# A change to a kernel

A Trainium2 kernel in raw Bass. Each change is traced through the code before it is run; then its result is given, and at the end why.

## The inputs

The reference program's inputs, by name, type and shape:

~~~text
x: float32 [3125, 256]
src: int32 [50000]
dst: int32 [50000]
edge_type_8: int32 [50000]
L0_gnn_W: float32 [8, 256, 256]
L0_gnn_W_root: float32 [256, 256]
L0_gnn_bias: float32 [256]
L0_ffn_Wr: float32 [256, 8]
L0_ffn_br: float32 [8]
L0_ffn_ln_g: float32 [8, 256]
L0_ffn_ln_b: float32 [8, 256]
L0_ffn_W1: float32 [8, 256, 1024]
L0_ffn_b1: float32 [8, 1024]
L0_ffn_W2: float32 [8, 1024, 256]
L0_ffn_b2: float32 [8, 256]
~~~

## The kernel

This version passes the check below. Parts that the changes do not touch are left out, as marked.

~~~python
from contextlib import ExitStack
import concourse.bass as bass
from concourse import mybir
P = 128
F32, F16 = mybir.dt.float32, mybir.dt.float16
I32, U32 = mybir.dt.int32, mybir.dt.uint32
ALU = mybir.AluOpType
ACT = mybir.ActivationFunctionType
AX = mybir.AxisListType
ENG = mybir.EngineType
ds = bass.ds
W_SCALE = 64.0
# ... lines 13 to 16 left out
def wait_from_first(eng, sem, value):
    if not (isinstance(value, int) and value <= 0):
        eng.wait_ge(sem, value)
def build(nc, a, out):
    N, D = a["x"].shape
    E = a["src"].shape[0]
    R = a["L0_gnn_W"].shape[0]
    NX = a["L0_ffn_Wr"].shape[1]
    H = a["L0_ffn_W1"].shape[2]
    NT = ceil_div(N, P)
    LAST = N - (NT - 1) * P
    ET = ceil_div(E, P)
    EC = ceil_div(ET, P)
    KC = D // P
    HC = H // P
    UNROLL = 8
    PAIRS = ET + NT - 1
    PW = ceil_div(PAIRS, UNROLL) * UNROLL
    DUMMY = NT
    ST = (2 * N) // P + NX
    assert PW <= 512 and ST % 2 == 0 and KC == 2 and NT % 2 == 1 and D == 256
    x, src, dst, typ = a["x"], a["src"], a["dst"], a["edge_type_8"]
    y_table = nc.dram_tensor("y_table", (N * R, D), F32).ap()
    counts = nc.dram_tensor("counts", (ET * P,), F32).ap()
    xn_table = nc.dram_tensor("xn_table", (NT * P, D), F32).ap()
    with ExitStack() as whole:
        def sem(name):
            return whole.enter_context(nc.semaphore(name))
        def sb(name, shape, dt, ctx=whole):
            return ctx.enter_context(nc.sbuf_tensor(name, shape, dt))
# ... lines 47 to 51 left out
        ones = sb("ones", [P, P], F32)
# ... lines 53 to 60 left out
        consts_ready, steps = sem("consts_ready"), sem("dve_steps")
# ... lines 62 to 66 left out
        def inverse_of_root(dve, result, root, value):
            link(dve, nc.vector.reciprocal(result[:], root[:]))
            link(dve, nc.vector.tensor_tensor(result[:], result[:], value[:], ALU.mult))
            link(dve, nc.vector.tensor_tensor(root[:], root[:], result[:], ALU.add))
            link(dve, nc.vector.tensor_scalar(root[:], root[:], 0.5, None, ALU.mult))
# ... lines 72 to 78 stand in the diff
            RD = (R + 1) * D
            X_GROUPS = ((0, 2), (2, 6), (6, 14), (14, NT))
            MID = 2047.0
            assert N <= 4096 and PAIRS < 2048
# ... lines 83 to 85 left out
            FULL_L = E // ET
            TAIL_L = E - FULL_L * ET
            xs = sb("xs", [P, NT, D], F32, s2)
            wg32 = sb("wg32", [P, KC, RD], F32, s2)
            wgh = sb("wgh", [P, KC, RD], F16, s2)
            wgl = sb("wgl", [P, KC, RD], F16, s2)
            bias_row = sb("bias_row", [P, D], F32, s2)
            raw = sb("raw", [2 * KC * NX + HC * NX, P], F32, s2)
            xt = sb("xt", [P, 2, 2, KC * P], F16, s2)
            ystage = sb("ystage", [P, 2, R, D], F32, s2)
# ... lines 96 to 99 left out
            rstd = [sb(f"rstd{g}", [P, b - f], F32, s2) for g, (f, b) in enumerate(X_GROUPS)]
            shift = [sb(f"shift1{g}", [P, b - f], F32, s2) for g, (f, b) in enumerate(X_GROUPS)]
# ... lines 102 to 108 stand in the diff
            before_end = sb("before_end", [P, EC, PW], F16, s2)
            iota_pair = sb("iota_pair", [P, PW], F32, s2)
            tile_no = sb("tile_no", [P, EC], F32, s2)
            iota_rel = sb("iota_rel", [P, R], F32, s2)
            first_i, last_i, last_s = (sb(n, [P, EC], I32, s2) for n in ("first_i", "last_i", "last_s"))
            last_m, first, last, span, totals, carry, begin, end, is_last, beyond, begin_v, end_v, offset = (
                sb(n, [P, EC], F32, s2) for n in (
                    "last_m", "first", "last", "span", "totals", "carry", "begin", "end", "is_last", "beyond",
                    "begin_v", "end_v", "offset"))
            blk_f, blk_raw, rel_from, cnt_one = (sb(n, [P, PW], F32, s2) for n in ("blk_f", "blk_raw", "rel_from", "cnt_one"))
            run_dst_i = sb("run_dst_i", [P, ET], I32, s2)
            run_typ_i = sb("run_typ_i", [P, ET], I32, s2)
            run_dst, run_typ, at_first, at_last = (sb(n, [P, ET], F32, s2) for n in ("run_dst", "run_typ", "at_first", "at_last"))
            same = sb("same", [P, ET + 1], F32, s2)
            type_hot = sb("type_hot", [P, R, ET], F32, s2)
            ahead = sb("ahead", [P, R, ET], F32, s2)
            behind = wg32[:].rearrange("p c n -> p (c n)")[:, 0:R * ET].rearrange("p (r e) -> p r e", r=R)
            edge_diag = sb("edge_diag", [P, 2, P], F32, s2)
            from_left, from_right = sb("from_left", [P, P], F32, s2), sb("from_right", [P, P], F32, s2)
            head_cnt, tail_cnt = sb("head_cnt", [P, R], F32, s2), sb("tail_cnt", [P, R], F32, s2)
            carried = sb("carried", [P, 2, R], F32, s2)
            run_cnt = sb("run_cnt", [P, ET], F32, s2)
# ... lines 131 to 133 left out
            p_edge = ps("p_edge", s2)
# ... lines 135 to 144 left out
            par_turned, par_kept = sem("par_turned"), sem("par_kept")
            spans_ready, prefix_made, prefix_kept = sem("spans_ready"), sem("prefix_made"), sem("prefix_kept")
# ... lines 147 to 152 stand in the diff
            run_cnt_ready, counts_stored, counts_loaded = sem("run_cnt_ready"), sem("counts_stored"), sem("counts_loaded")
            cnt_split, cnt_made = sem("cnt_split"), sem("cnt_made")
            bias_loaded = sem("bias_loaded")
            y_rows = y_table[0:(NT - 1) * P * R, :].rearrange("(t p r) d -> t p (r d)", p=P, r=R)
            y_last = y_table[(NT - 1) * P * R:N * R, :].rearrange("(p r) d -> p (r d)", r=R)
# ... lines 158 to 163 left out
            with nc.Block() as block:
                @block.sync
                def _(sp):
                    def load_x(g):
                        f, b = X_GROUPS[g]
                        full = min(b, NT - 1)
                        sp.dma_start(xs[:, f:full, :], x[f * P:full * P, :].rearrange("(t p) d -> p t d", p=P)
                                     ).then_inc(x_loaded[g], 16)
                        if b == NT:
                            sp.dma_start(xs[0:LAST, NT - 1, :], x[(NT - 1) * P:N, :]).then_inc(x_loaded[g], 16)
                    def load_runs():
                        for t, i in ((run_dst_i, dst), (run_typ_i, typ)):
                            sp.dma_start(t[0:FULL_L, :], i[0:FULL_L * ET].rearrange("(p e) -> p e", e=ET)).then_inc(runs_loaded, 16)
                            sp.dma_start(t[FULL_L:FULL_L + 1, 0:TAIL_L], i[FULL_L * ET:E].rearrange("(p e) -> p e", p=1)
                                         ).then_inc(runs_loaded, 16)
                    def bounce_counts():
                        sp.wait_ge(run_cnt_ready, 1)
                        sp.dma_start(counts.rearrange("(p e) -> p e", e=ET), run_cnt[:]).then_inc(counts_stored, 16)
                        sp.wait_ge(counts_stored, 16)
# ... lines 183 to 195 left out
                    sp.wait_ge(pads_set, 7)
# ... lines 197 to 204 left out
                    for t in range(NT - 1):
                        for evicted, h in ((y_left, 0), (y_right, 1)):
                            sp.wait_ge(evicted, 2 * t + 2)
# ... lines 208 to 216 left out
                    for q in range(NY):
                        sp.wait_ge((y_left, y_right)[q // 2], 2 * (NT - 1) + q % 2 + 1)
                        sp.dma_start(y_last[:, 2 * q * D:2 * (q + 1) * D],
                                     ystage[0:LAST, (NT - 1) % 2, 2 * q:2 * (q + 1), :].rearrange("p r d -> p (r d)")
                                     ).then_inc(y_stored[(NT - 1) % 2], 16)
                    sp.wait_ge(y_stored[0], 32 * (NT // 2) + 16 * NY)
                    sp.wait_ge(y_stored[1], 32 * (NT // 2))
                @block.gpsimd
                def _(pool):
                    imp = dict(allow_small_or_imprecise_dtypes=True)
                    pool.memset(ones[:], 1.0).then_inc(ident_base, 1)
# ... lines 228 to 233 stand in the diff
                    pool.memset(typ_i[:, EC - 1, :], 0).then_inc(pads_set, 1)
                    pool.memset(cnt_f[:, EC - 1, :], 0.0).then_inc(pads_set, 1)
                    pool.memset(run_dst_i[:], -1).then_inc(pads_set, 1)
                    pool.memset(run_typ_i[:], 0).then_inc(pads_set, 1)
                    pool.iota(iota_row[:], [[1, P]], base=0, channel_multiplier=0, **imp).then_inc(consts_ready, 1)
                    pool.iota(iota_col[:], [[P, NT]], base=0, channel_multiplier=1, **imp).then_inc(consts_ready, 1)
                    pool.iota(iota_pair[:], [[1, PW]], base=0, channel_multiplier=0, **imp).then_inc(consts_ready, 1)
                    pool.iota(iota_rel[:], [[1, R]], base=0, channel_multiplier=0, **imp).then_inc(consts_ready, 1)
                    pool.iota(tile_no[:], [[P, EC]], base=0, channel_multiplier=1, **imp).then_inc(consts_ready, 1)
                    pool.affine_select(out=lower[:], in_=ones[:], compare_op=ALU.is_gt, fill=0.0,
                                       base=0, pattern=[[1, P]], channel_multiplier=-1).then_inc(consts_ready, 1)
                    pool.affine_select(out=upper[:], in_=ones[:], compare_op=ALU.is_gt, fill=0.0,
                                       base=0, pattern=[[-1, P]], channel_multiplier=1).then_inc(consts_ready, 1)
                @block.tensor
                def _(pe):
                    nr = raw.shape[0]
                    def turn(t):
                        pe.wait_ge(xn_made, t + 1)
                        for c in range(KC):
                            mm = pe.transpose(p_turn[t % 2][:, c * P:(c + 1) * P], xs[:, t, c * P:(c + 1) * P], ident[:])
                        mm.then_inc(turned, 1)
                    def product(t, q):
# ... lines 256 to 264 left out
                        for n, (xp, wp, c) in enumerate(terms):
                            mm = pe.matmul(o, xt[:, t % 2, xp, c * P:(c + 1) * P], wp[:, c, piece(q)],
                                           start=(n == 0), stop=(n == len(terms) - 1))
                        mm.then_inc(y_made if q < NY else root_made, 1)
                    def pair_columns(parts, made):
                        for k, values in enumerate(parts):
                            for c in range(EC):
# ... lines 272 to 278 stand in the diff
                        for q in range(NY + 1):
# ... lines 280 to 289 stand in the diff
                            pair_columns((off_h,), off_made)
                        if t == 10:
                            pe.wait_ge(blk_kept, 1)
# ... lines 293 to 306 stand in the diff
                                      ).then_inc(carried_made, 1)
                        if t == 18:
                            pe.wait_ge(carried_kept, 1)
                            pe.wait_ge(params_loaded, 48)
                            pe.transpose(p_edge[:, 0:nr], raw[:], ident[0:nr, 0:nr]).then_inc(par_turned, 1)
                        if t == 22:
                            pe.wait_ge(par_kept, 1)
                            pe.wait_ge(cnt_split, 1)
                            pair_columns((cnt_hi, cnt_lo), cnt_made)
                @block.scalar
                def _(act):
# ... lines 318 to 365 left out
                def _(dve):
# ... lines 367 to 400 left out
                    def find_spans():
# ... lines 402 to 408 left out
                        link(dve, V.tensor_reduce(last_m[:], dst_h[:], AX.X, ALU.max))
                        link(dve, V.tensor_scalar(last_i[:], last_m[:], MID, None, ALU.add))
# ... lines 411 to 414 left out
                    def find_begins():
                        dve.wait_ge(prefix_made, 1)
                        V.memset(carry[:, 0:1], 0.0)
                        link(dve, V.tensor_copy(totals[:], p_edge[:, EC:2 * EC]))
                        for c in range(1, EC):
                            link(dve, V.tensor_tensor(carry[:, c:c + 1], carry[:, c - 1:c], totals[:, c - 1:c], ALU.add))
                        ins = V.tensor_tensor(begin[:], p_edge[:, 0:EC], carry[:], ALU.add)
                        ins.then_inc(prefix_kept, 1)
                        dve.wait_ge(prefix_kept, 1)
                        V.tensor_tensor(begin_v[:], begin[:], beyond[:], ALU.add)
                        V.tensor_tensor(offset[:], first[:], begin[:], ALU.subtract)
                        link(dve, V.tensor_tensor(end[:], begin[:], span[:], ALU.add))
# ... lines 427 to 432 stand in the diff
                        link(dve, ins)
                        for c in range(EC):
                            V.scalar_tensor_tensor(pair_hot[:, c, :], iota_pair[:], begin_v[:, c:c + 1],
                                                   before_end[:, c, :], ALU.is_ge, ALU.mult).then_inc(hot_ready, 1)
                    def keep_blocks():
                        dve.wait_ge(off_made, 1)
                        V.tensor_tensor(blk_raw[:], p_edge[:, 0:PW], iota_pair[:], ALU.add).then_inc(blk_kept, 1)
# ... lines 440 to 442 left out
                    def keep_dst():
                        dve.wait_ge(dst_made, 1)
                        link(dve, V.tensor_scalar(rel_from[:], blk_f[:], -float(P), MID, ALU.mult, ALU.add))
# ... lines 446 to 452 stand in the diff
                        V.memset(same[:, ET:ET + 1], 0.0)
                        V.tensor_copy(run_typ[:], run_typ_i[:])
                        link(dve, V.tensor_copy(run_dst[:], run_dst_i[:]))
                        V.tensor_tensor(same[:, 1:ET], run_dst[:, 1:ET], run_dst[:, 0:ET - 1], ALU.is_equal)
                        V.tensor_scalar(at_first[:], run_dst[:], run_dst[:, 0:1], None, ALU.is_equal)
                        V.tensor_scalar(at_last[:], run_dst[:], run_dst[:, ET - 1:ET], None, ALU.is_equal)
                        V.tensor_scalar(edge_diag[:, 0, :], ident[:], run_dst[:, 0:1], None, ALU.mult)
                        link(dve, V.tensor_scalar(edge_diag[:, 1, :], ident[:], run_dst[:, ET - 1:ET], None, ALU.mult))
                        V.engine_nop().then_inc(diag_ready, 1)
                    def type_hots():
                        link(dve, V.tensor_tensor(type_hot[:], run_typ[:].unsqueeze(1).to_broadcast([P, R, ET]),
                                                  iota_rel[:].unsqueeze(2).to_broadcast([P, R, ET]), ALU.is_equal))
                    def count_ahead(types):
                        for r in types:
                            ins = V.tensor_tensor_scan(ahead[:, r, :], same[:, 0:ET], type_hot[:, r, :], 0.0, ALU.mult, ALU.add)
# ... lines 468 to 477 left out
                    def carry_masks():
                        dve.wait_ge(ends_made, 1)
                        V.scalar_tensor_tensor(from_left[:], p_edge[:, 0:P], run_dst[:, ET - 1:ET], lower[:], ALU.is_equal, ALU.mult)
                        link(dve, V.scalar_tensor_tensor(from_right[:], p_edge[:, P:2 * P], run_dst[:, 0:1], upper[:],
                                                         ALU.is_equal, ALU.mult))
                        V.engine_nop().then_inc(masks_ready, 1)
                    def keep_carried():
                        dve.wait_ge(carried_made, 1)
                        V.tensor_copy(carried[:].rearrange("p a r -> p (a r)"), p_edge[:, 0:2 * R]).then_inc(carried_kept, 1)
# ... lines 487 to 501 left out
                    def weights():
                        dve.wait_ge(cnt_made, 1)
                        link(dve, V.tensor_scalar(cnt_one[:], p_edge[:, 0:PW], 1.0, None, ALU.max))
                        V.reciprocal(weight[:], cnt_one[:])
                    def keep_params():
                        dve.wait_ge(par_turned, 1)
                        V.tensor_copy(params[:], p_edge[:, 0:params.shape[1]]).then_inc(par_kept, 1)
                    V.memset(acc[:, NT, :], 0.0)
                    statistics(0)
                    shifts(0)
                    turned_lo(0)
# ... lines 513 to 519 stand in the diff
                        wait_from_first(dve, y_stored[t % 2], 32 * (t // 2))
                        evict(t, 2)
                        evict(t, 3)
# ... lines 523 to 526 left out
                        if t == 1:
                            find_spans()
                        if t == 2:
# ... lines 530 to 544 stand in the diff
                            count_ahead(range(0, 2))
                        if t == 9:
                            keep_blocks()
# ... lines 548 to 550 left out
                        if t == 11:
                            keep_dst()
                            count_ahead(range(7, R))
                            count_behind(range(0, 1))
# ... lines 555 to 561 stand in the diff
                            ends_counts()
                        if t == 16:
                            keep_carried()
# ... lines 565 to 576 left out
                        if t == 23:
                            weights()
        w1h = sb("w1h", [P, KC * NX, H], F16)
# ... lines 580 to 586 stand in the diff
            PIECES = 4 * KC * NX
            LO_FROM, LO_EVERY = 6, 5
            gathered = sb("gathered", [P, RING, D], F32, s3)
            hot_w = sb("hot_w", [P, HOTS, P], F32, s3)
            wstage = [sb(f"wstage{k}", [P, HALF_H], F32, s3) for k in range(2)]
            p_sum = [ps(f"p_sum{k}", s3) for k in range(SUMS)]
            rows_in = [sem(f"edge_rows_in{u}") for u in range(UNITS)]
# ... lines 594 to 600 stand in the diff
            def w_part(n, part):
                i, half = n // 2 % (KC * NX), n % 2
                if n < PIECES // 2:
                    return (w1h, w1l)[part][:, i, half * HALF_H:(half + 1) * HALF_H]
                return w2[:, i, half * HC // 4:(half + 1) * HC // 4, part, :]
            def staged(n):
                return wstage[n % 2][:] if n < PIECES // 2 else wstage[n % 2][:].rearrange("p (q d) -> p q d", d=D)
# ... lines 608 to 644 stand in the diff
                    V = nc.vector
                    def weigh(p):
                        wait_from_first(dve, summed, p - HOTS + 1)
                        V.tensor_scalar(hot_w[:, p % HOTS, :], iota_row[:], dst_rel[:, p:p + 1], weight[:, p:p + 1],
                                        ALU.is_equal, ALU.mult).then_inc(hots_weighed, 1)
                    def blocks_of(p):
                        return nc.values_load_multi_w_load_instructions(
                            blk[0:1, p:p + UNROLL], engines=(ENG.DVE,), min_val=0, max_val=DUMMY,
                            skip_runtime_bounds_check_because="clamped to DUMMY on chip")[1]
                    def add(p, no):
                        dve.wait_ge(summed, p + 1)
                        wait_from_first(dve, added, p)
                        here = acc[:, ds(no, 1), :].rearrange("p a d -> p (a d)")
                        V.tensor_tensor(here, p_sum[p % SUMS][:, 0:D], here, ALU.add).then_inc(added, 1)
                    def weight_lo(n):
                        dve.wait_ge(w_hi, n + 1)
                        V.scalar_tensor_tensor(w_part(n, 1), staged(n), W_SCALE, w_part(n, 0),
                                               ALU.mult, ALU.subtract).then_inc(w_lo, 1)
                    for p in range(AHEAD):
                        weigh(p)
                    for p in range(PAIRS):
                        if p % UNROLL == 0:
                            nos = blocks_of(p)
                        add(p, nos[p % UNROLL])
                        if p + AHEAD < PAIRS:
                            weigh(p + AHEAD)
                        n, off = divmod(p - LO_FROM, LO_EVERY)
                        if off == 0 and 0 <= n < PIECES:
                            weight_lo(n)
# ... lines 674 to 685 left out
        with ExitStack() as s4:
# ... lines 687 to 704 left out
            with nc.Block() as block:
                @block.sync
                def _(sp):
                    def load(g):
                        par = g % 2
                        if g == NG - 1:
                            sp.dma_start(x_in[:, par, 0:TG - 1, :], row_group(g * TG, TG - 1, x)).then_inc(x_in_loaded[par], 16)
                            sp.dma_start(x_in[0:LAST, par, TG - 1, :], x[(NT - 1) * P:N, :]).then_inc(x_in_loaded[par], 16)
                        else:
                            sp.dma_start(x_in[:, par, :, :], row_group(g * TG, TG, x)).then_inc(x_in_loaded[par], 16)
                    load(0)
                    load(1)
                    sp.dma_start(b2_rows[:], a["L0_ffn_b2"].partition_broadcast(P)).then_inc(b2_loaded, 16)
                    for g in range(NG + 1):
                        if g < NG:
                            sp.wait_ge(x1_ready, g + 1)
                            if g + 2 < NG:
                                load(g + 2)
                            sp.dma_start(row_group(g * TG, TG, out), acc[:, g * TG:(g + 1) * TG, :]).then_inc(x1_stored, 16)
                        if g > 0:
                            sp.wait_ge(xn_ready, g)
                            sp.dma_start(row_group((g - 1) * TG, TG, xn_table), xn[:]).then_inc(xn_stored, 16)
                    sp.dma_start(out[NT * P:N + P, :], acc[0:N + P - NT * P, NT, :]).then_inc(x1_stored, 16)
                @block.vector
                def _(dve):
# ... lines 730 to 767 left out
                def _(act):
                    EARLY = 2
                    def keep(g, t):
                        act.wait_ge(turned, TG * g + (t + 1))
                        if t < 2:
                            wait_from_first(act, tile_logit, TG * g)
                        else:
                            act.wait_ge(tile_logit, TG * g + (t - 1))
                        nc.scalar.activation(xr_t[:, t % 2, :], p_turn[t % 2][:, 0:D], ACT.Copy).then_inc(kept, 1)
                    for g in range(NG + 1):
                        act.wait_ge(var_ready, g + 1)
                        nc.scalar.activation(std[:], var_eps[:], ACT.Sqrt).then_inc(root_ready, 1)
                        if g > 0:
                            for t in range(EARLY, TG):
                                keep(g - 1, t)
                        if g == NG:
                            break
                        act.wait_ge(shift_ready, g + 1)
                        for t in range(TG):
                            nc.scalar.activation(xr[:, g % 2, t, :], acc[:, g * TG + t, :], ACT.Identity, bias=shift[:, t:t + 1],
                                                 scale=rstd[:, 0, t:t + 1], accum_out=total[:, t:t + 1]).then_inc(xr_ready, 1)
                        for t in range(TG):
                            act.wait_ge(xr_ready, TG * g + (t + 1))
                            wait_from_first(act, squared_steps, TG * g + t)
                            nc.scalar.activation(squared, xr[:, g % 2, t, :], ACT.Square,
                                                 accum_out=squares[:, t:t + 1]).then_inc(squared_steps, 1)
                            if t < EARLY:
                                keep(g, t)
                @block.tensor
                def _(pe):
                    pe.wait_ge(rows_loaded, 32)
                    for g in range(NG):
                        def turn(t):
                            pe.wait_ge(xr_ready, TG * g + (t + 1))
                            if t < 2:
                                wait_from_first(pe, kept, TG * g)
                            else:
                                pe.wait_ge(kept, TG * g + (t - 1))
                            for c in range(KC):
                                mm = pe.transpose(p_turn[t % 2][:, c * P:(c + 1) * P], xr[:, g % 2, t, c * P:(c + 1) * P], ident[:])
                            mm.then_inc(turned, 1)
                        wait_from_first(pe, logit_kept, g - 1)
                        turn(0)
                        for t in range(TG):
                            if t + 1 < TG:
                                turn(t + 1)
                            pe.wait_ge(kept, TG * g + (t + 1))
                            for c in range(KC):
                                mm = pe.matmul(p_logit[g % 2][:, t * NX:(t + 1) * NX], xr_t[:, t % 2, c * P:(c + 1) * P],
                                               wr[:, c, :], start=(c == 0), stop=(c == KC - 1))
                            mm.then_inc(tile_logit, 1)
        with ExitStack() as s4b:
# ... lines 820 to 829 left out
            fill, tiles_f, begin_e, end_e, base_e = (arr(n, [NX]) for n in ("fill", "tiles_f", "begin_e", "end_e", "base_e"))
# ... lines 831 to 843 left out
            with nc.Block() as block:
                @block.sync
                def _(sp):
                    sp.wait_ge(x1_stored, 16 * (NG + 1))
                    sp.wait_ge(xn_stored, 16 * NG)
                @block.gpsimd
                def _(pool):
                    imp = dict(allow_small_or_imprecise_dtypes=True)
                    pool.iota(iota_e[:], [[1, NX]], base=0, channel_multiplier=0, **imp).then_inc(iotas_ready, 1)
                    pool.iota(iota_slot[:], [[1, ST]], base=0, channel_multiplier=0, **imp).then_inc(iotas_ready, 1)
                    pool.iota(trash[:], [[0, 1]], base=N + 1, channel_multiplier=1, **imp).then_inc(iotas_ready, 1)
                    for u in range(2 * NG):
                        k, tiles = u % 2, slice(u // 2 * TG, (u // 2 + 1) * TG)
                        pool.wait_ge(tile_hots, u + 1)
                        pool.tensor_tensor(tile_vals[:, k, :, 0, :], tile_hot[:, k, :, :],
                                           tok1[:, tiles].unsqueeze(2).to_broadcast([P, TG, ST]),
                                           ALU.mult).then_inc(token_vals, 1)
                @block.scalar
                def _(act):
                    act.wait_ge(gap_ready, 1)
                    nc.scalar.activation(ratio[:], gap[:], ACT.Exp).then_inc(ratio_ready, 1)
                @block.tensor
                def _(pe):
                    pe.wait_ge(chosen_ready, 1)
                    flat = chosen[:].rearrange("p t e -> p (t e)")
                    pe.matmul(p_rank[:, 0:NT * NX], lower[:], flat, start=True, stop=True)
                    pe.matmul(p_tot[:, 0:NT * NX], ones[:], flat, start=True, stop=True).then_inc(ranks_ready, 1)
                    for u in range(2 * NG):
                        pe.wait_ge(token_vals, u + 1)
                        pe.wait_ge(weight_vals, u + 1)
                        for t in range(TG):
                            mm = pe.matmul(p_slot[:, 0:2 * ST], row_hot[:, u % 2, t, :],
                                           tile_vals[:, u % 2, t, :, :].rearrange("p a s -> p (a s)"),
                                           start=(u + t == 0), stop=(u == 2 * NG - 1 and t == TG - 1))
                        mm.then_inc(vals_used, 1)
                @block.vector
                def _(dve):
# ... lines 881 to 937 left out
                    for u in range(2 * NG):
                        k, tiles = u % 2, slice(u // 2 * TG, (u // 2 + 1) * TG)
                        wait_from_first(dve, vals_used, u - 1)
                        V.tensor_tensor(tile_hot[:, k, :, :], iota_slot[:].unsqueeze(1).to_broadcast([P, TG, ST]),
                                        slot_tile[:, k, tiles].unsqueeze(2).to_broadcast([P, TG, ST]),
                                        ALU.is_equal).then_inc(tile_hots, 1)
# ... lines 944 to 953 left out
        with ExitStack() as s5:
# ... lines 955 to 972 left out
            rows_in = [sem("slot_rows_in0"), sem("slot_rows_in1")]
# ... lines 974 to 980 left out
            def experts_of(engine, lo, n):
                return nc.values_load_multi_w_load_instructions(
                    tile_expert[0:1, ds(lo, n)], engines=(engine,), min_val=0, max_val=NX - 1,
                    skip_runtime_bounds_check_because="clamped on chip")[1]
# ... lines 985 to 990 left out
            with nc.Block() as block:
                @block.gpsimd
                def _(pool):
                    def gather(s, half, par):
                        if exists(s):
                            pool.wait_ge(read_set, s + 1)
                            wait_from_first(pool, turned, s - 1)
                            pool.sem_inc(issue_clear)
                            pool.indirect_dma_start(
                                out=rows[:, par, :], out_offset=None, in_=xn_table[:, :],
                                in_offset=bass.IndirectOffsetOnAxis(ap=read_now[:, par:par + 1], axis=0),
                            ).then_inc(rows_in[par], 16)
                    def add_out(s, half, par):
                        if exists(s):
# ... lines 1005 to 1008 left out
                            pool.sem_inc(issue_clear)
# ... lines 1010 to 1023 left out
                def _(act):
                    def set_read(s, half, par):
                        if exists(s):
                            wait_from_first(act, rows_in[par], 16 * half)
                            nc.scalar.activation(read_now[:, par:par + 1], slot_read[:, ds(s, 1)], ACT.Copy).then_inc(read_set, 1)
                    def set_add(s, half, par):
                        if exists(s):
                            wait_from_first(act, y_added[par], 16 * half)
                            nc.scalar.activation(add_now[:, par:par + 1], slot_add[:, ds(s, 1)], ACT.Copy).then_inc(add_set, 1)
# ... lines 1033 to 1062 left out
                def _(pe):
                    def turn(s, half, par):
                        if exists(s):
                            pe.wait_ge(rows_in[par], 16 * half + 16)
                            for c in range(KC):
                                mm = pe.transpose(p_x[:, c * P:(c + 1) * P], rows[:, par, c * P:(c + 1) * P], ident[:])
                            mm.then_inc(turned, 1)
                    def up(s, par, expert, hc):
# ... lines 1071 to 1075 left out
                        for c in range(KC):
                            at = ds(expert * (KC * H) + (c * H + hc * P), P)
                            for n, (wp, xp) in enumerate(((w1h_f, xe_h), (w1h_f, xe_l), (w1l_f, xe_h))):
                                mm = pe.matmul(p_h[k][:, q * P:(q + 1) * P], wp[:, at], xp[:, par, c, :],
                                               start=(c + n == 0), stop=(c == KC - 1 and n == 2))
                        if q == HALF - 1:
                            mm.then_inc(hidden_made, 1)
                    def down(s, par, expert, hc):
# ... lines 1084 to 1089 left out
                        mm = pe.matmul(p_y[par][:, 0:D], h_l[:, par, hc * P:(hc + 1) * P], w2_f[:, ds(at, D)],
                                       start=False, stop=(hc == HC - 1))
                        if hc == HC - 1:
                            mm.then_inc(y_made, 1)
# ... lines 1094 to 1111 left out
                def _(dve):
                    V = nc.vector
                    def apply_ln(s, par, expert):
                        if exists(s):
                            dve.wait_ge(turned, s + 1)
                            wait_from_first(dve, xe_ready, s)
                            for c in range(KC):
                                V.tensor_scalar(xe[:, c, :], p_x[:, c * P:(c + 1) * P], params[:, ds(expert * KC + (G0 + c), 1)],
                                                params[:, ds(expert * KC + (B0 + c), 1)], ALU.mult, ALU.add).then_inc(xe_made, 1)
# ... lines 1121 to 1124 left out
                    def weigh(s, half, par, expert):
                        if exists(s):
# ... lines 1127 to 1136 left out
                            V.tensor_scalar(y[:, par, :], y0[:], slot_w[:, ds(s, 1)], None, ALU.mult).then_inc(y_ready, 1)
# ... lines 1138 to 1163 left out
    for name, value in inputs.items():
        value = np.ascontiguousarray(value)
# ... lines 1166 to 1172 left out
~~~

## The check

Each version is built for the chip and then run in the instruction-level simulator with its race detector on. The run must end, and the outputs must be finite and agree with the reference within bounds. A version can fail by a data race, a semaphore race, a deadlock, NaN or inf, wrong values, a read of memory that it has not written, or a refusal by the build. The simulator fills memory that was never written with NaN and refuses most reads of bytes that still belong to an earlier tile.

## Change 1, to the kernel above

~~~diff
--- before.py
+++ after.py
@@ -72,7 +72,9 @@
             link(dve, nc.vector.reciprocal(result[:], root[:]))
         dst_rel = sb("dst_rel", [P, PW], F32)
         weight = sb("weight", [P, PW], F32)
-        row_idx = sb("row_idx", [P, PW], U32)
+        row_idx = sb("row_idx", [P, EC * P], U32)
+        RING = 32
+        tile_need, tile_slot = sb("tile_need", [P, PW], I32), sb("tile_slot", [P, PW], I32)
         blk = sb("blk", [P, PW], I32)
         with ExitStack() as s2:
             NY = R * D // 512
@@ -102,7 +104,9 @@
             dst_i = sb("dst_i", [P, EC, P], I32, s2)
             src_i = sb("src_i", [P, EC, P], I32, s2)
             typ_i = sb("typ_i", [P, EC, P], I32, s2)
-            dst_h, src_h, typ_h, off_h = (sb(n, [P, EC, P], F16, s2) for n in ("dst_h", "src_h", "typ_h", "off_h"))
+            dst_h, src_h, typ_h, off_h, tile_h = (sb(n, [P, EC, P], F16, s2) for n in ("dst_h", "src_h", "typ_h", "off_h", "tile_h"))
+            ident_h = sb("ident_h", [P, P], F16, s2)
+            tile_int = sb("tile_int", [P, PW], I32, s2)
             cnt_f = sb("cnt_f", [P, EC, P], F32, s2)
             cnt_hi, cnt_lo = sb("cnt_hi", [P, EC, P], F16, s2), sb("cnt_lo", [P, EC, P], F16, s2)
             pair_hot = sb("pair_hot", [P, EC, PW], F16, s2)
@@ -147,6 +151,7 @@
             hot_ready = sem("hot_ready")
             off_made, blk_kept, dst_made, dst_kept = sem("off_made"), sem("blk_kept"), sem("dst_made"), sem("dst_kept")
             seg_made, row_kept = sem("seg_made"), sem("row_kept")
+            tile_made, tile_kept = sem("tile_made"), sem("tile_kept")
             diag_ready, ends_made, masks_ready = sem("diag_ready"), sem("ends_made"), sem("masks_ready")
             ends_counted = sem("ends_counted")
             carried_made, carried_kept = sem("carried_made"), sem("carried_kept")
@@ -228,6 +233,8 @@
                     pool.wait_ge(ident_base, 1)
                     pool.affine_select(out=ident[:], in_=ones[:], compare_op=ALU.is_equal, fill=0.0,
                                        base=0, pattern=[[-1, P]], channel_multiplier=1).then_inc(consts_ready, 1)
+                    pool.affine_select(out=ident_h[:], in_=ones[:], compare_op=ALU.is_equal, fill=0.0,
+                                       base=0, pattern=[[-1, P]], channel_multiplier=1).then_inc(consts_ready, 1)
                     pool.memset(xs[:, NT - 1, :], 0.0).then_inc(pads_set, 1)
                     pool.memset(dst_i[:, EC - 1, :], -1).then_inc(pads_set, 1)
                     pool.memset(src_i[:, EC - 1, :], 0).then_inc(pads_set, 1)
@@ -272,7 +279,7 @@
                                 mm = pe.matmul(p_edge[:, 0:PW], values[:, c, :], pair_hot[:, c, :],
                                                start=(k + c == 0), stop=(k == len(parts) - 1 and c == EC - 1))
                         mm.then_inc(made, 1)
-                    pe.wait_ge(consts_ready, 8)
+                    pe.wait_ge(consts_ready, 9)
                     turn(0)
                     for t in range(NT):
                         pe.wait_ge(xt_lo, t + 1)
@@ -280,10 +287,21 @@
                             product(t, q)
                             if q == 1 and t + 1 < NT:
                                 turn(t + 1)
-                        if t == 3:
+                        if t == 2:
                             pe.wait_ge(spans_ready, 1)
+                            for c in range(EC):
+                                pe.matmul(p_edge[:, c * P:(c + 1) * P], src_h[:, c, :], ident_h[:], start=True, stop=False)
+                                mm = pe.matmul(p_edge[:, c * P:(c + 1) * P], typ_h[:, c, :], ident_h[:], start=False, stop=True)
+                            mm.then_inc(seg_made, 1)
+                        if t == 4:
+                            pe.wait_ge(row_kept, 1)
                             pe.matmul(p_edge[:, 0:EC], lower[:], span[:], start=True, stop=True)
                             pe.matmul(p_edge[:, EC:2 * EC], ones[:], span[:], start=True, stop=True).then_inc(prefix_made, 1)
+                        if t == 6:
+                            pe.wait_ge(prefix_kept, 1)
+                            pe.wait_ge(diag_ready, 1)
+                            pe.matmul(p_edge[:, 0:2 * P], ones[:], edge_diag[:].rearrange("p a b -> p (a b)"),
+                                      start=True, stop=True).then_inc(ends_made, 1)
                         if t == 8:
                             pe.wait_ge(masks_ready, 1)
                             pe.wait_ge(hot_ready, EC)
@@ -293,14 +311,9 @@
                             pair_columns((dst_h,), dst_made)
                         if t == 12:
                             pe.wait_ge(dst_kept, 1)
-                            pair_columns((src_h, typ_h), seg_made)
-                        if t == 5:
-                            pe.wait_ge(prefix_kept, 1)
-                            pe.wait_ge(diag_ready, 1)
-                            pe.matmul(p_edge[:, 0:2 * P], ones[:], edge_diag[:].rearrange("p a b -> p (a b)"),
-                                      start=True, stop=True).then_inc(ends_made, 1)
+                            pair_columns((tile_h,), tile_made)
                         if t == 15:
-                            pe.wait_ge(row_kept, 1)
+                            pe.wait_ge(tile_kept, 1)
                             pe.wait_ge(ends_counted, 1)
                             pe.matmul(p_edge[:, 0:R], from_left[:], tail_cnt[:], start=True, stop=True)
                             pe.matmul(p_edge[:, R:2 * R], from_right[:], head_cnt[:], start=True, stop=True
@@ -427,6 +440,7 @@
                         link(dve, V.tensor_tensor(end_v[:], end[:], is_last[:], ALU.add))
                         for c in range(EC):
                             V.tensor_scalar(off_h[:, c, :], ones[:], offset[:, c:c + 1], None, ALU.mult)
+                            V.tensor_scalar(tile_h[:, c, :], ones[:], tile_no[:, c:c + 1], None, ALU.mult)
                     def pair_hots():
                         for c in range(EC):
                             ins = V.tensor_scalar(before_end[:, c, :], iota_pair[:], end_v[:, c:c + 1], None, ALU.is_lt)
@@ -446,7 +460,13 @@
                         V.tensor_tensor(dst_rel[:], rel_from[:], p_edge[:, 0:PW], ALU.add).then_inc(dst_kept, 1)
                     def keep_rows():
                         dve.wait_ge(seg_made, 1)
-                        V.tensor_scalar(row_idx[:], p_edge[:, 0:PW], MID * R, None, ALU.add).then_inc(row_kept, 1)
+                        V.tensor_scalar(row_idx[:], p_edge[:, 0:EC * P], MID * R, None, ALU.add).then_inc(row_kept, 1)
+                    def keep_tiles():
+                        dve.wait_ge(tile_made, 1)
+                        V.tensor_scalar(tile_need[:], p_edge[:, 0:PW], 1.0, None, ALU.add)
+                        V.tensor_copy(tile_int[:], p_edge[:, 0:PW]).then_inc(tile_kept, 1)
+                        dve.wait_ge(tile_kept, 1)
+                        V.tensor_scalar(tile_slot[:], tile_int[:], RING - 1, None, ALU.bitwise_and)
                     def run_marks():
                         dve.wait_ge(runs_loaded, 64)
                         V.memset(same[:, 0:1], 0.0)
@@ -513,7 +533,7 @@
                     for q in range(NY + 1):
                         weight_lo(q)
                     dve.wait_ge(bias_loaded, 16)
-                    dve.wait_ge(consts_ready, 8)
+                    dve.wait_ge(consts_ready, 9)
                     for t in range(NT):
                         if t + 1 < NT:
                             turned_lo(t + 1)
@@ -530,15 +550,16 @@
                             statistics(2)
                         if t == 3:
                             shifts(2)
+                            keep_rows()
                             run_marks()
                         if t == 4:
+                            type_hots()
+                        if t == 5:
                             find_begins()
-                        if t == 5:
-                            type_hots()
                         if t == 6:
-                            carry_masks()
                             pair_hots()
                         if t == 7:
+                            carry_masks()
                             statistics(3)
                         if t == 8:
                             shifts(3)
@@ -555,7 +576,7 @@
                         if t == 12:
                             count_behind(range(1, 4))
                         if t == 13:
-                            keep_rows()
+                            keep_tiles()
                             count_behind(range(4, 6))
                         if t == 14:
                             count_behind(range(6, R))
@@ -580,7 +601,7 @@
         w1l = sb("w1l", [P, KC * NX, H], F16)
         w2 = sb("w2", [P, 2 * NX, HC // 2, 2, D], F16)
         with ExitStack() as s3:
-            RING, UNIT, HOTS, SUMS = 16, 2, 8, 4
+            UNIT, HOTS, SUMS = 2, 8, 4
             UNITS = RING // UNIT
             AHEAD = 6
             HALF_H = H // 2
@@ -594,7 +615,7 @@
             hots_weighed, summed, added = sem("hots_weighed"), sem("summed"), sem("added")
             w_loaded = [sem("w_piece0_loaded"), sem("w_piece1_loaded")]
             w_hi, w_lo = sem("w_hi"), sem("w_lo")
-            gather_clear = sem("gather_clear")
+            gather_clear, tiles_in = sem("gather_clear"), sem("tiles_in")
             w1_src = a["L0_ffn_W1"].rearrange("e (c k) h -> (e c) k h", k=P)
             w2_src = a["L0_ffn_W2"].rearrange("e (f q k) d -> (e f) k q d", f=2, k=P)
             assert LO_FROM + LO_EVERY * PIECES < PAIRS
@@ -608,37 +629,55 @@
             with nc.Block() as block:
                 @block.sync
                 def _(sp):
-                    for n in range(PIECES):
+                    for t in range(0, ET, UNIT):
+                        n = min(UNIT, ET - t)
+                        sp.wait_ge(rows_in[t // UNIT % UNITS], 16 * (UNIT * (t // RING) + n))
+                        sp.sem_inc(tiles_in, n)
+                @block.gpsimd
+                def _(pool):
+                    for t in range(ET):
+                        if t % UNIT == 0 and t + UNIT > RING:
+                            pool.wait_ge(summed, t + UNIT - RING + NT - 1)
+                            pool.sem_inc(gather_clear)
+                        pool.indirect_dma_start(
+                            out=gathered[:, t % RING, :], out_offset=None, in_=y_table[:, :],
+                            in_offset=bass.IndirectOffsetOnAxis(ap=row_idx[:, t:t + 1], axis=0),
+                        ).then_inc(rows_in[t // UNIT % UNITS], 16)
+                @block.scalar
+                def _(act):
+                    def load(n):
                         i, half = n // 2 % (KC * NX), n % 2
-                        wait_from_first(sp, w_lo, n - 1)
+                        wait_from_first(act, w_lo, n - 1)
                         if n < PIECES // 2:
                             source = w1_src[i, :, half * HALF_H:(half + 1) * HALF_H]
                         else:
                             source = w2_src[i, :, half * HC // 4:(half + 1) * HC // 4, :]
-                        sp.dma_start(staged(n), source).then_inc(w_loaded[n % 2], 16)
-                @block.gpsimd
-                def _(pool):
-                    for p in range(PAIRS):
-                        if p % UNIT == 0 and p >= RING:
-                            pool.wait_ge(summed, p - RING + UNIT)
-                            pool.sem_inc(gather_clear)
-                        pool.indirect_dma_start(
-                            out=gathered[:, p % RING, :], out_offset=None, in_=y_table[:, :],
-                            in_offset=bass.IndirectOffsetOnAxis(ap=row_idx[:, p:p + 1], axis=0),
-                        ).then_inc(rows_in[p // UNIT % UNITS], 16)
-                @block.scalar
-                def _(act):
+                        act.dma_start(staged(n), source).then_inc(w_loaded[n % 2], 16)
+                    load(0)
+                    load(1)
                     for n in range(PIECES):
                         act.wait_ge(w_loaded[n % 2], 16 * (n // 2) + 16)
                         nc.scalar.activation(w_part(n, 0), staged(n), ACT.Copy, scale=W_SCALE).then_inc(w_hi, 1)
+                        if n + 2 < PIECES:
+                            load(n + 2)
                 @block.tensor
                 def _(pe):
+                    def tiles_of(p):
+                        need = nc.values_load_multi_w_load_instructions(
+                            tile_need[0:1, p:p + UNROLL], engines=(ENG.PE,), min_val=1, max_val=ET,
+                            skip_runtime_bounds_check_because="a tile's number and one")[1]
+                        slot = nc.values_load_multi_w_load_instructions(
+                            tile_slot[0:1, p:p + UNROLL], engines=(ENG.PE,), min_val=0, max_val=RING - 1,
+                            skip_runtime_bounds_check_because="masked to the ring on chip")[1]
+                        return need, slot
                     for p in range(PAIRS):
+                        if p % UNROLL == 0:
+                            need, slot = tiles_of(p)
                         pe.wait_ge(hots_weighed, p + 1)
-                        if p % UNIT == 0:
-                            pe.wait_ge(rows_in[p // UNIT % UNITS], 16 * (UNIT * (p // RING) + min(UNIT, PAIRS - p)))
+                        pe.wait_ge(tiles_in, need[p % UNROLL])
                         wait_from_first(pe, added, p - SUMS + 1)
-                        pe.matmul(p_sum[p % SUMS][:, 0:D], hot_w[:, p % HOTS, :], gathered[:, p % RING, :],
+                        pe.matmul(p_sum[p % SUMS][:, 0:D], hot_w[:, p % HOTS, :],
+                                  gathered[:, ds(slot[p % UNROLL], 1), :].rearrange("p a d -> p (a d)"),
                                   start=True, stop=True).then_inc(summed, 1)
                 @block.vector
                 def _(dve):
~~~

### Trace

1. Hunks in order.
 - Persistent: `row_idx` becomes [P, EC*P]. `RING = 32`, `tile_need` and `tile_slot` are new.
 - s2: `tile_h`, `ident_h`, `tile_int` and semaphores `tile_made`, `tile_kept` are new.
 - Pool: one more `affine_select`, into `ident_h`; `consts_ready` waits go from 8 to 9.
 - PE: transposes of `src_h`, `typ_h` at t=2. Prefix moves from 3 to 4, ends from 5 to 6. `tile_h` takes the columns at t=12, and t=15 waits on `tile_kept`.
 - DVE: `keep_rows` at 3, `type_hots` at 4, `find_begins` at 5, `carry_masks` at 7, `keep_tiles` at 13.
 - s3: the gather runs per edge tile through a 32-slot ring. Sync forwards `rows_in` to `tiles_in`. Weight loads move to the ACT queue. PE reads a slot held in a register.

2. `consts_ready` count: `ident`, `ident_h`, five iotas, `lower`, `upper` make 9. PE and DVE wait for 9. Any wait in the left-out ACT lines is unseen.

3. Does the t=2 product give the right row numbers? `matmul(p_edge[:, c*P:(c+1)*P], src_h[:, c, :], ident_h[:])` gives out[e, k] = src_h[k, c, e]. Column c*P+k is therefore tile c*P+k, matching `tile_no` (`[[P, EC]]`, multiplier 1). Both operands are fp16. The pads of chunk EC-1 are memset for dst, src and typ, so identity zeros should meet finite numbers. The correction stays `MID * R`, as for the former one-hot sum.

4. PSUM flags at t=2: the chunks share a bank, and each `start=True` clears the bank's written bits. Each chunk's two matmuls are consecutive, so the clear for chunk c+1 comes after chunk c has been accumulated, and data is not cleared. Width: ET+NT-1 <= PW <= 512 gives EC <= 4, so at most 512 fp32, exactly one 2 KiB bank.

5. Are `src_h` and `typ_h` written before PE t=2? PE waits on `spans_ready`, raised in `find_spans` at DVE t=1. The lines around the conversions and the increment are left out, so their place cannot be confirmed. Nothing printed contradicts them preceding `spans_ready`.

6. `p_edge` hand-offs:
 - t=2 writes; DVE t=3 `keep_rows` reads and raises `row_kept`; PE t=4 waits for it.
 - PE t=4 `prefix_made`; DVE t=5 `find_begins`, `prefix_kept` on the last p_edge read; PE t=6 waits for it.
 - PE t=6 also needs `diag_ready`, raised by `run_marks` at DVE t=3. DVE t=7 `carry_masks` reads, and PE t=8 waits on `masks_ready` and `hot_ready` EC (`pair_hots`, t=6).
 - `blk_kept` guards t=10, `dst_kept` t=12, and `tile_kept` t=15 after `keep_tiles` at t=13.
 Each of these DVE waits is for PE work of an earlier loop number, and each of these PE waits is for DVE work of an earlier one. No cycle appears. `type_hots` at 4 follows `run_marks` at 3 and precedes `count_ahead` at 8.

7. `keep_tiles`: `tile_need` reads p_edge without its own increment, and the following `tensor_copy` carries `tile_kept`. Could PE t=15 overtake the first read? The Trainium skill's PSUM page calls the VectorE queue strict FIFO, and the second copy is behind the first there. The same DVE also evicts tile 14 before PE gets through t=15. `tile_int` is waited for before the `bitwise_and`, and int32 in and out with mask 31 is a legal bit operation.

8. `tile_h` is written in `find_begins`, before the `pair_hot` instructions whose `hot_ready` PE awaited at t=8. PE reads it at t=12. Numbers up to 511 are exact in fp16. `lhsT` is constant across its columns, so every output row, row 0 included, holds the tile number. Pairs past the real total: `end_v = end + is_last` and the DUMMY clamp imply that the last tile stretches over them, giving need ET and slot (ET-1)&31.

9. Is a slot overwritten early? A pair of tile j has index at most j+NT-1. At t=32 the pool waits `summed >= 32+2-32+NT-1 = NT+1`. Slots 0 and 1 hold tiles 0 and 1, whose last pair index is at most NT, i.e. NT+1 sums. Exact. At t=30, `t + UNIT > RING` is 32 > 32, false, and slots 30 and 31 are fresh.

10. Does that wait deadlock? The highest pair needed has index t+NT-31 (t=32: index NT). If every tile has one pair, that pair needs tile t+NT-31. Pool has issued only tiles below t, so NT-31 < 0 would be required, i.e. NT <= 30. Checking the count: summed >= t+UNIT-RING+NT-1 = t+NT-31 sums, so the last index is t+NT-32. At t=32 this is NT+1 sums, index NT, tile at most NT: equal to t+NT-32. The earlier index was one too high.

11. Corrected condition: t+NT-32 <= t-1, so NT <= 31. The asserts give N <= 4096, hence NT <= 32, and `NT % 2 == 1` leaves at most 31. With NT=31 the pair needs tile t-1, already issued with a complete unit, so sync can forward it. Last trip: even t <= ET-1 asks for at most ET+NT-32 sums, under PAIRS.

12. Semaphores: `rows_in[u]` waits are 16*(2*(t//32)+n), that is 32, then 64, with an odd tail 16 more. These are full counts. Could round-two increments meet a round-one wait? Pool t=32 follows pair NT, whose tile is at least 1, so need is at least 2. PE passed `tiles_in` 2, so sync had passed unit 0's wait. The same arithmetic holds for each t. `tiles_in` has one raiser in order. Data reaches PE through DMA, `rows_in`, sync, `tiles_in`.

13. PE operand: `ds(slot, 1)` with a rearrange follows the `acc` pattern, and a register-held moving operand already appears as `w2_f[:, ds(at, D)]`. Slices p:p+8 end within PW. `tile_slot` is finished in the s2 Block and read in a later one. Sixteen loaded values per group on PE is more than DVE's eight; no printed limit decides it.

14. ACT loads: load(0) and load(1) go out freely. load(2) waits `w_lo >= 1`, which DVE gives at p=6 after `w_hi` 1, already raised by activation 0. Activation n follows load(n+1), needing `w_lo >= n`, which needs `w_hi >= n`, raised earlier. `wstage[n%2]` is rewritten only after both readers finished. No cycle with sync, which now waits only for gathers.

15. Space: `gathered` grows by 16 KiB to 32 KiB, with about 4 KiB more for the two persistent integer arrays. A total is not formed. Eight more unit semaphores and three others are added; the total is not printed.

16. Weighing: no fault follows from the printed lines. The riskiest new access is the gather into a reused slot, closed by `pool.wait_ge(summed, t + UNIT - RING + NT - 1)` with NT <= 31. What remains open is space, PE registers and the hidden place of `src_h`. The forecast is a pass.

Verdict before the run: it passes the check (chance of passing: 78 in 100).

### Result

The version was refused by the build.

~~~text
loaded_wait: it waits on a semaphore against a value that is loaded from memory and that nothing bounds; a chip waits for ever on a negative one: load it with value_load(min_val=, max_val=), which asserts them, or wait against max(value, 0): ['PE_tmp_load_tile_need_10033', 'PE_tmp_load_tile_need_10034', 'PE_tmp_load_tile_need_10035', 'PE_tmp_load_tile_need_10036', 'PE_tmp_load_tile_need_10037', 'PE_tmp_load_tile_need_10038', 'PE_tmp_load_
~~~

## Trying a fix

The build refuses a semaphore wait whose operand comes from memory with nothing to bound it, because a negative value would block a chip for ever. The names it prints, `PE_tmp_load_tile_need_10033` and the next ones, belong to the `tile_need` load in `tiles_of`; the list is cut. Change 1 feeds those values to `pe.wait_ge(tiles_in, need[p % UNROLL])`. The load names `min_val=1, max_val=ET`, but its `skip_runtime_bounds_check_because` argument omits the assertion, so the limits are only claimed. A repair can enforce them before the wait. Restoring the check at the load does that and keeps the exact per-tile wait. `tile_slot`, `blk` and `tile_expert` are loaded with the same argument, but no printed wait takes their values, so they need no edit.

~~~diff
--- before.py
+++ after.py
@@ -665,6 +665,5 @@
                     def tiles_of(p):
                         need = nc.values_load_multi_w_load_instructions(
-                            tile_need[0:1, p:p + UNROLL], engines=(ENG.PE,), min_val=1, max_val=ET,
-                            skip_runtime_bounds_check_because="a tile's number and one")[1]
+                            tile_need[0:1, p:p + UNROLL], engines=(ENG.PE,), min_val=1, max_val=ET)[1]
                         slot = nc.values_load_multi_w_load_instructions(
                             tile_slot[0:1, p:p + UNROLL], engines=(ENG.PE,), min_val=0, max_val=RING - 1,
~~~

Without the skip argument the load should assert 1 to ET on PE, which is the bound that the message asks for. Every value is a tile number plus one, and columns past the last pair likely hold ET or 1, so the assertion should hold. The new risks are the form that this helper's assertion takes, its PE registers beside sixteen loaded values, and a race or space fault hidden by the refusal. A pass is more likely than not. Chance of passing: 70 in 100.

The patched version passed the check.

The run confirms that the load with its bounds check restored is accepted, and that no race, wrong value or register shortage lay behind the refusal; the patched version was not run on a chip. The patch cures the fault: 1 to ET is now asserted before the wait. It gives up no part of the change. That the columns past the last pair hold ET or 1 remains a guess at left-out lines.

## Why change 1 failed

The rule comes from the message: a semaphore wait may not compare against a value loaded from memory unless the program itself bounds that value. A declared `min_val` whose check is waived is no such bound.

Before the change these lines were protected by constants. PE waited on `rows_in` against `16 * (UNIT * (p // RING) + min(UNIT, PAIRS - p))`, a number fixed when the kernel is built. By the code, `tile_need` is a tile number plus 1.0, so the bound alters no correct value.

On a chip. The build refuses this version, so no program exists and nothing reaches a chip.

The trace in hindsight. Step 13 went wrong. It treated the loaded values as operands and a register budget: "`ds(slot, 1)` with a rearrange follows the `acc` pattern". It never asked what `need` is used for. Steps 8 and 12 worked out its values (ET at the most, at least 2 by pair NT) and assumed that a correct value makes a legal wait.

No earlier use of a skipped load was a precedent: the values that `blocks_of` loads from `blk` only index `acc[:, ds(no, 1), :]`, while `need` is the first value from memory that a printed wait takes.

Step 10 first put the last pair one too high, then corrected it within the same step; NT <= 31 holds on recount. The recounts of step 9 (NT+1 sums at t=32), step 2 (9 constants) and step 15 (`gathered` from 16 to 32 KiB) also hold. Step 16 was wrong that "no fault follows from the printed lines": the load with its check skipped and the wait on its value are both printed. It left space and PE registers open; the refusal concerned neither, and the patched version passed.

To carry over. When a change makes a semaphore wait's target a value loaded from memory, check that the code bounds it below by a runtime assert or a maximum; a `min_val` whose check is skipped does not count, even if the same form was accepted for an address.
